# A change to a kernel

A Trainium2 kernel in raw Bass. Each change is traced through the code before it is run; then its result is given, and at the end why.

## The inputs

From the reference program:

~~~python
kernel_name = 'mk_xattn_seq_d2_seqx_r8_ae09c7'
~~~

The reference program's inputs, by name, type and shape:

~~~text
x: float32 [32, 56, 128]
ctx_1024: float32 [32, 1500, 128]
mask_BxS_bf0: bool [32, 56]
L0_xattn_sa_wqkv: float32 [128, 384]
L0_xattn_sa_wproj: float32 [128, 128]
L0_xattn_sa_bproj: float32 [128]
L0_xattn_ed_wkv: float32 [128, 256]
L0_xattn_ed_wq: float32 [128, 128]
L0_xattn_ed_wproj: float32 [128, 128]
L0_xattn_ed_bproj: float32 [128]
L0_xattn_ff_w1: float32 [128, 512]
L0_xattn_ff_b1: float32 [512]
L0_xattn_ff_w2: float32 [512, 128]
L0_xattn_ff_b2: float32 [128]
L0_xattn_ln1_g: float32 [128]
L0_xattn_ln1_b: float32 [128]
L0_xattn_ln2_g: float32 [128]
L0_xattn_ln2_b: float32 [128]
L0_xattn_ln3_g: float32 [128]
L0_xattn_ln3_b: float32 [128]
L1_xattn_Wq: float32 [128, 128]
L1_xattn_bq: float32 [128]
L1_xattn_Wk: float32 [128, 128]
L1_xattn_bk: float32 [128]
L1_xattn_Wv: float32 [128, 128]
L1_xattn_bv: float32 [128]
L1_xattn_Wo: float32 [128, 128]
L1_xattn_bo: float32 [128]
L1_xattn_ln_g: float32 [128]
L1_xattn_ln_b: float32 [128]
~~~

## The kernel

This version passes the check below. Parts that the changes do not touch are left out, as marked.

~~~python
from contextlib import ExitStack, contextmanager
import concourse.bass as bass
from concourse import mybir
from concourse.alu_op_type import AluOpType as ALU
F32 = mybir.dt.float32
F32R = mybir.dt.float32r
U8 = mybir.dt.uint8
ACT = mybir.ActivationFunctionType
AX = mybir.AxisListType
B, T, J, C, H = 32, 56, 1500, 128, 16
D = C // H
FF = 4 * C
GH = 4
G = H // GH
HT = H * T
GT = GH * T
NT = 12
JP = J // NT
JB = J // 3
SM = HT // 128
KROWS = 96 + SM
VH = D + 1
VW = 168
TOK = B * T
PT = 2 * T
NP = B // 2
NU = 8
# ... lines 28 to 33 stand in the diff
    with ExitStack() as stack:
        def sb(name, shape, dt=F32):
            return stack.enter_context(nc.sbuf_tensor(name, shape, dt))
        s = {
            "ident": sb("ident", [128, 128]),
            "head_mask": sb("head_mask", [128, H]),
            "quad_mask": sb("quad_mask", [128, GH]),
            "minus_half": sb("minus_half", [128, NT]),
            "zero_cols": sb("zero_cols", [128, 1]),
            "rows": sb("rows", [PT, 6, C]),
            "cols": sb("cols", [C, 9]),
            "bq_scaled": sb("bq_scaled", [C, 1]),
# ... lines 46 to 52 stand in the diff
        s["wq1"] = sb("wq1", [C, C])
        for layer in (0, 1):
            s[f"wk{layer}"] = sb(f"wk{layer}", [C, C])
            s[f"wv{layer}"] = sb(f"wv{layer}", [C, C])
            s[f"wo{layer}"] = sb(f"wo{layer}", [C, C])
        ps = stack.enter_context(nc.psum_tensor("ps", [128, 8, 512], F32))
        with ExitStack() as own:
            for name, shape in (("wqkv", [C, 3 * C]), ("wproj", [C, C]), ("wproj_heads", [C, GH, C]), ("w1", [C, FF]), ("w2", [C, 4, C]),
                                ("ed_wkv", [C, 2 * C]), ("b1_cols", [C, 4]), ("causal", [128, T]),
                                ("causal_low", [128, T]), ("wq0", [C, C]), ("x_all", [PT, NP, C])):
                s[name] = own.enter_context(nc.sbuf_tensor(name, shape, F32))
            s["pad"] = own.enter_context(nc.sbuf_tensor("pad", [128, NP, T], U8))
            setup(nc, s, own, ps, x, mask, w)
            with ExitStack() as inner:
                inputs = {name: inner.enter_context(nc.sbuf_tensor(name, shape, F32)) for name, shape in (
                    ("a_qT", [C, TOK]), ("a_kT", [C, B, T]), ("a_v", [T, B, C]), ("a_x_b", [PT, NP, C]))}
                with ExitStack() as own:
                    projections_and_ff(nc, s, own, ps, inputs)
                with ExitStack() as own:
                    self_attention(nc, s, own, ps, inputs)
        for layer in (0, 1):
            with ExitStack() as own:
                cross_attention(nc, s, own, ps, ctx, layer)
            with ExitStack() as own:
                after_cross(nc, s, own, ps, layer, out)
@contextmanager
def semaphores(nc, prefix, names):
    m = {n: nc.alloc_semaphore(prefix + n) for n in names}
    yield m
    nc.clear_and_free_semaphores(list(m.values()))
    nc.all_engine_barrier()
def wait_alone(eng, gates, sem, value):
    eng.wait_ge(sem, value)
    eng.sem_inc(gates, 1)
COLS = ["L0_xattn_ln1_g", "L0_xattn_ln1_b", "L0_xattn_ln2_g", "L0_xattn_ln2_b", "L0_xattn_ln3_g",
        "L0_xattn_ln3_b", "L1_xattn_bq", "L1_xattn_bk", "L1_xattn_bv"]
LN1_G, LN1_B, LN2_G, LN2_B, LN3_G, LN3_B, BQ, BK, BV = range(9)
ROWS = ["L0_xattn_sa_bproj", "L0_xattn_ed_bproj", "L0_xattn_ff_b2", "L1_xattn_bo", "L1_xattn_ln_g",
        "L1_xattn_ln_b"]
SA_B, ED_B, FF_B2, BO, LN_G, LN_B = range(6)
SCALE = [C ** -0.5, D ** -0.5]
def setup(nc, s, own, ps, x, mask, w):
    m = own.enter_context(semaphores(nc, "su_", ["loaded", "pad_zeroed", "mask_loaded", "consts", "consts_dve", "bias_ready", "folded"]))
    loaded, consts, consts_dve = m["loaded"], m["consts"], m["consts_dve"]
    bias_ready, folded = m["bias_ready"], m["folded"]
    loads = [
        (s["x_all"][:, :, :], x.rearrange("b t d -> (b t) d").rearrange("(n p) d -> p n d", p=PT)),
        (s["wqkv"][:, :], w["L0_xattn_sa_wqkv"]),
        (s["wproj"][:, :], w["L0_xattn_sa_wproj"]),
        (s["w1"][:, :], w["L0_xattn_ff_w1"]),
        (s["w2"][:, :, :], w["L0_xattn_ff_w2"].rearrange("(k p) n -> p k n", p=C)),
        (s["ed_wkv"][:, :], w["L0_xattn_ed_wkv"]),
        (s["wq0"][:, :], w["L0_xattn_ed_wq"]),
        (s["wo0"][:, :], w["L0_xattn_ed_wproj"]),
        (s["wq1"][:, :], w["L1_xattn_Wq"]),
        (s["wk1"][:, :], w["L1_xattn_Wk"]),
        (s["wv1"][:, :], w["L1_xattn_Wv"]),
        (s["wo1"][:, :], w["L1_xattn_Wo"]),
        (s["b1_cols"][:, :], w["L0_xattn_ff_b1"].rearrange("(k p) -> p k", p=C)),
    ]
    loads += [(s["cols"][:, i:i + 1], w[n].unsqueeze(1)) for i, n in enumerate(COLS)]
    loads += [(s["rows"][:, i, :], w[n].unsqueeze(0).to_broadcast([PT, C])) for i, n in enumerate(ROWS)]
    with nc.Block() as block:
        @block.sync
        def _(sp):
            with nc.allow_non_contiguous_dma("parameters as columns, once"):
                for dst, src in loads[::2]:
                    sp.dma_start(dst, src).then_inc(loaded, 16)
                sp.wait_ge(m["pad_zeroed"], 1)
                for u in range(2):
                    sp.dma_start(s["pad"][64 * u:64 * u + T, :, :],
                                 mask.rearrange("(n u) s -> u n s", u=2)[u:u + 1, :, :].to_broadcast([T, NP, T])
                                 ).then_inc(m["mask_loaded"], 16)
                sp.wait_ge(m["mask_loaded"], 32)
        @block.scalar
        def _(act):
            with nc.allow_non_contiguous_dma("parameters as columns, once"):
                for dst, src in loads[1::2]:
                    act.dma_start(dst, src).then_inc(loaded, 16)
# ... lines 132 to 164 left out
        def _(dve):
# ... lines 166 to 176 left out
            nc.vector.tensor_tensor(s["rows"][:, FF_B2, :], s["rows"][:, FF_B2, :], s["rows"][:, ED_B, :],
# ... lines 178 to 189 left out
class Counts:
# ... lines 191 to 196 left out
    def part(self, name, item, k):
# ... lines 198 to 204 left out
def projections_and_ff(nc, s, own, ps, inputs):
# ... lines 206 to 211 left out
    per = {"stat": UP, "aggr": UP, "ve_done": 1, "rstd_done": 1, "xhat_done": UP, "transposed": 1, "h1": 1,
           "h3": 1, "k_proj": 1, "q_proj": 1, "v_proj": 1, "kT": 1, "qT": 1, "v": 1, "hidden": 2, "relu": 4,
           "ff_proj": 1, "ff": 1, "gates": 1, "x_b": 1}
    m = Counts(own.enter_context(semaphores(nc, "f_", list(per))), per)
    m.give_credit(nc)
    def statistics(dve, n, u):
        dve.wait_ge(*m.done("xhat_done", n - 2))
        for p in range(UP):
            nc.vector.bn_stats(stats[u][:, p, :],
                               x_all[:, bass.ds(n * UP + p, 1), :].rearrange("p a n -> p (a n)")
                               ).then_inc(m["stat"], 1)
        wait_alone(dve, m["gates"], *m.done("stat", n))
# ... lines 224 to 227 left out
    def normalise(dve, n, u):
        dve.wait_ge(*m.done("rstd_done", n))
        dve.wait_ge(*m.done("transposed", n - 2))
        for p in range(UP):
            nc.vector.tensor_scalar(xhat[u][:, p, :], x_all[:, bass.ds(n * UP + p, 1), :].rearrange("p a n -> p (a n)"),
# ... lines 233 to 239 left out
    def read_keys(dve, n):
        dve.wait_ge(*m.done("k_proj", n))
        nc.vector.tensor_copy(inputs["a_kT"][:, bass.ds(n * UB, UB), :],
                              ps[:, 1, 0:UT].rearrange("p (b t) -> p b t", t=T)).then_inc(m["kT"], 1)
    def read_values(dve, n):
        dve.wait_ge(*m.done("v_proj", n))
        nc.vector.tensor_copy(inputs["a_v"][:, bass.ds(n * UB, UB), :],
                              ps[0:T, 3, :].rearrange("p (b n) -> p b n", n=C)).then_inc(m["v"], 1)
    def read_ff(dve, n):
        dve.wait_ge(*m.done("ff_proj", n))
        nc.vector.tensor_tensor(s["resid"][:, bass.ds(n * UP, UP), :],
                                ps[0:PT, 6, 0:UP * C].rearrange("p (a n) -> p a n", n=C),
                                s["rows"][:, FF_B2, :].unsqueeze(1).to_broadcast([PT, UP, C]), ALU.add
# ... lines 253 to 258 left out
    def add_projection_bias(pool, n):
        nc.gpsimd.tensor_tensor(x_b[:, bass.ds(n * UP, UP), :], x_all[:, bass.ds(n * UP, UP), :],
                                s["rows"][:, SA_B, :].unsqueeze(1).to_broadcast([PT, UP, C]), ALU.add
# ... lines 262 to 267 left out
    def read_queries(act, n):
        act.wait_ge(*m.done("q_proj", n))
        nc.scalar.activation(inputs["a_qT"][:, bass.ds(n * UT, UT)], ps[:, 2, 0:UT], ACT.Copy, scale=SCALE[0]
                             ).then_inc(m["qT"], 1)
    def relu(act, n, u):
        act.wait_ge(*m.done("ff_proj", n - 2))
        for k in range(4):
            if k % 2 == 0:
                act.wait_ge(*m.part("hidden", n, k // 2 + 1))
# ... lines 277 to 292 left out
    def project_values(pe, n, u):
        wait_alone(pe, m["gates"], *m.done("v", n - 1))
        for j in range(UB):
            mm = nc.tensor.matmul(ps[0:T, 3, C * j:C * j + C], h1T[u][:, T * j:T * j + T],
                                  s["wqkv"][:, 2 * C:3 * C], start=True, stop=True)
        mm.then_inc(m["v_proj"], 1)
    def project_hidden(pe, n, u):
        pe.wait_ge(*m.done("h3", n))
        for k in range(4):
            if k % 2 == 0:
                pe.wait_ge(*m.part("relu", n - 1, k + 2))
# ... lines 304 to 339 left out
    def tensor_step(pe, n, u, has):
# ... lines 341 to 344 left out
        if has(0):
            project_hidden(pe, n, u)
            project_values(pe, n, u)
# ... lines 348 to 361 left out
def run_steps(eng, step, first, looped, end, count):
    for i in range(first, looped[0]):
# ... lines 364 to 369 left out
def self_attention(nc, s, own, ps, inputs):
# ... lines 371 to 374 left out
    scores, negmax, probs = two("scores", [128, H, T]), two("negmax", [128, H]), two("probs", [128, H, T])
# ... lines 376 to 383 left out
    per = {"k_blocked": 2, "q_staged": 1, "v_staged": 1, "scored": 1, "masked": 2, "maximum": 1, "shifted": 1,
           "exped": 1, "denom_done": 1, "rden_done": 1, "p_turned": TJ, "p_read": TJ, "divided": 1, "weighed": 1,
           "weighed_read": 1, "projected": 1, "r1_done": 1, "stat": 1, "aggr": 1, "ve_done": 1,
           "rstd_done": 1, "xhat_done": 1, "transposed": 1, "h2_done": 1, "q_projected": 1, "q32_done": 1,
           "q_hi_done": 1, "q_lo_done": 1, "resid_done": 1, "gates": 1, "pe_gates": 1, "prepared": 1}
    m = Counts(own.enter_context(semaphores(nc, "a_", list(per))), per)
    m.give_credit(nc)
    def block_keys(pool, j, u):
        pool.wait_ge(*m.done("scored", j - 2))
        for w in range(2):
            nc.gpsimd.tensor_tensor(kblk[u][:, w, :, :],
                                    kT[:, bass.ds(2 * j + w, 1), :].to_broadcast([C, H, T]),
                                    s["head_mask"][:, :].unsqueeze(2).to_broadcast([C, H, T]),
                                    ALU.mult).then_inc(m["k_blocked"], 1)
    def divide(pool, j, u):
        pool.wait_ge(*m.done("rden_done", j))
        nc.gpsimd.tensor_tensor(probs[u][:, :, :], probs[u][:, :, :],
                                rden[u][:, :].unsqueeze(2).to_broadcast([128, H, T]), ALU.mult
                                ).then_inc(m["divided"], 1)
    def extend_residual(pool, j, u):
        pool.wait_ge(*m.done("r1_done", j))
        nc.gpsimd.tensor_tensor(s["resid"][:, bass.ds(j, 1), :], s["resid"][:, bass.ds(j, 1), :],
# ... lines 406 to 411 left out
    def low_queries(pool, j, u):
        pool.wait_ge(*m.done("q_hi_done", j))
        nc.gpsimd.tensor_tensor(s["q_lo"][:, bass.ds(j * PT, PT)], q32[u][:, :],
                                s["q_hi"][:, bass.ds(j * PT, PT)].bitcast(F32), ALU.subtract
# ... lines 416 to 421 left out
    def denominators(dve, j, u):
        dve.wait_ge(*m.done("exped", j))
        nc.vector.tensor_reduce(denom[u][:, :], probs[u][:, :, :], AX.X, ALU.add).then_inc(m["denom_done"], 1)
# ... lines 425 to 427 left out
    def mask_and_shift(dve, j, u):
        dve.wait_ge(*m.done("scored", j))
        dve.wait_ge(*m.done("exped", j - 2))
        for half in range(2):
            hs = slice(8 * half, 8 * half + 8)
            nc.vector.tensor_tensor(scores[u][:, hs, :], ps[:, 4 + half, 0:8 * T].rearrange("p (h t) -> p h t", t=T),
                                    bias[:, bass.ds(j, 1), :].to_broadcast([128, 8, T]), ALU.add
# ... lines 435 to 442 left out
    def residual_and_statistics(dve, j, u):
# ... lines 444 to 446 left out
        nc.vector.tensor_tensor(r1[u][:, :].unsqueeze(1), ps[0:PT, 7, 0:C].unsqueeze(1),
                                x_b[:, bass.ds(j, 1), :], ALU.add).then_inc(m["r1_done"], 1)
        dve.wait_ge(*m.done("r1_done", j))
        nc.vector.bn_stats(stats[u][:, :], r1[u][:, :]).then_inc(m["stat"], 1)
        wait_alone(dve, m["gates"], *m.done("stat", j))
# ... lines 452 to 454 left out
    def stage_queries(act, j, u):
        act.wait_ge(*m.done("scored", j - 2))
        nc.scalar.activation(q_pair[u][:, :, 0:T], qT[:, bass.ds(j * PT, PT)].rearrange("p (w t) -> p w t", t=T),
                             ACT.Copy).then_inc(m["q_staged"], 1)
    def stage_values(act, j, u):
        act.wait_ge(*m.done("weighed", j - 2))
        nc.scalar.activation(v_pair[u][:, :, :], v_all[:, bass.ds(2 * j, 2), :], ACT.Copy
                             ).then_inc(m["v_staged"], 1)
    def exponential(act, j, u):
        act.wait_ge(*m.done("shifted", j))
        nc.scalar.activation(probs[u][:, :, :], scores[u][:, :, :], ACT.Exp).then_inc(m["exped"], 1)
    def read_probabilities(act, j, u):
        act.wait_ge(*m.done("weighed", j - 2))
        for k in range(TJ):
            act.wait_ge(*m.part("p_turned", j, k + 1))
# ... lines 470 to 482 left out
    def high_queries(act, j, u):
# ... lines 484 to 487 left out
        nc.scalar.activation(s["q_hi"][:, bass.ds(j * PT, PT)], q32[u][:, :], ACT.Copy).then_inc(m["q_hi_done"], 1)
    def score(pe, j, u):
# ... lines 490 to 497 left out
        mm.then_inc(m["scored"], 1)
    def turn_probabilities(pe, j, u):
        pe.wait_ge(*m.done("divided", j))
        for k in range(TJ):
            wait_alone(pe, m["pe_gates"], *(m.part("p_read", j, k - 1) if k >= 2 else
                                            m.part("p_read", j - 1, k + TJ - 1)))
            for h in range(TH * k, TH * k + TH):
                mm = nc.tensor.transpose(ps[0:T, k % 2, 128 * (h % TH):128 * (h % TH) + 128], probs[u][:, h, :],
# ... lines 506 to 518 left out
    def weigh_values(pe, j, u):
# ... lines 520 to 522 left out
        for w in range(2):
            for g in range(G):
# ... lines 525 to 553 left out
        if has(-1):
            read_weighed(act, p - 1, 1 - u)
        if has(3):
            stage_queries(act, p + 3, 1 - u)
        if has(0):
            read_probabilities(act, p, u)
        if has(1):
            exponential(act, p + 1, 1 - u)
        if has(-2):
            gain(act, p - 2, u)
            high_queries(act, p - 2, u)
        if has(2):
            stage_values(act, p + 2, u)
    def tensor_step(pe, p, u, has):
        if has(0):
            turn_probabilities(pe, p, u)
        if has(-1):
            project_out(pe, p - 1, 1 - u)
        if has(-2):
            transpose_xhat(pe, p - 2, u)
        if has(2):
            score(pe, p + 2, u)
        if has(-2):
            project_queries(pe, p - 2, u)
        if has(0):
            weigh_values(pe, p, u)
    with nc.Block() as block:
        @block.vector
        def _(dve):
            for u in range(2):
                nc.vector.memset(q_pair[u][:, :, :], 0.0).then_inc(m["prepared"], 1)
            nc.vector.scalar_tensor_tensor(out=bias[:, :, :], in0=s["pad"][:, :, :], scalar=MASKED,
                                           in1=s["causal"][:, :].unsqueeze(1).to_broadcast([128, NP, T]),
                                           op0=ALU.mult, op1=ALU.add).then_inc(m["prepared"], 1)
    with nc.Block() as block:
        @block.vector
        def _(dve):
            run_steps(dve, vector_step, -3, (2, NP - 4), NP + 2, NP)
        @block.gpsimd
        def _(pool):
            run_steps(pool, gpsimd_step, -3, (2, NP - 4), NP + 2, NP)
        @block.scalar
        def _(act):
            run_steps(act, scalar_step, -3, (2, NP - 4), NP + 2, NP)
        @block.tensor
        def _(pe):
            run_steps(pe, tensor_step, -3, (2, NP - 4), NP + 2, NP)
def cross_attention(nc, s, own, ps, ctx, layer):
    def sb(name, shape, dt=F32):
        return own.enter_context(nc.sbuf_tensor(f"c{layer}_{name}", shape, dt))
    raw = [sb(f"raw{u}", [JP, NT, C]) for u in range(2)]
    xhat = [sb(f"xhat{u}", [JP, NT, C]) for u in range(2)] if layer == 0 else raw
    stats = sb("stats", [JP, NT, 6])
    mv = sb("mv", [JP, NT, 2])
    ve = sb("ve", [JP, NT])
    rstd = sb("rstd", [JP, NT])
    ctxT = sb("ctxT", [C, J])
    k_hi = sb("k_hi", [C, J], F32R)
    k_lo = sb("k_lo", [C, J], F32R)
# ... lines 613 to 635 stand in the diff
    AHEAD = 3 if layer == 0 else 2
    def load(sp, q, u):
        sp.dma_start(raw[u][:, :, :].rearrange("p n d -> p (n d)").unsqueeze(1),
                     ctx_rows[:, bass.ds(q, 1), :]).then_inc(m[f"loaded{u}"], 16)
    def load_ahead(sp, b, u):
        if layer == 0:
            sp.wait_ge(m["normed"], b + 2 + CREDIT["normed"])
        else:
            sp.wait_ge(m["transposed"], 3 * (b + 1) + CREDIT["transposed"])
        load(sp, b + AHEAD, (u + AHEAD) % 2)
    def copy_keys(sp, q, u, first):
        sp.wait_ge(m["k_hi_done"], 3 * (q + 1))
        sp.wait_ge(m["k_lo_done"], 3 * (q + 1))
        if not first:
            sp.wait_ge(m["scored"], 12 * (q - 1) + CREDIT["scored"])
        for part, src in enumerate((k_hi, k_lo, k_hi)):
# ... lines 652 to 663 stand in the diff
        qT = s["q_hi"][:, bass.ds(q * T, T)].bitcast(F32)
        nc.gpsimd.tensor_tensor(q_blk[u][:, :, :], qT.unsqueeze(1).to_broadcast([C, H, T]),
                                s["head_mask"][:, :].unsqueeze(2).to_broadcast([C, H, T]), ALU.mult
                                ).then_inc(m["q_blk_done"], 1)
# ... lines 668 to 677 stand in the diff
    def ones_of_values(pool, u):
        nc.gpsimd.memset(v_op[u][:, :, :], 1.0).then_inc(m["value_ones"], 1)
    def reciprocal_deviation(pool, q):
        pool.wait_ge(m["ve_done"], q + 1)
        nc.gpsimd.tensor_tensor(rstd[:, :], ve[:, :], s["minus_half"][0:JP, :], ALU.pow
                                ).then_inc(m["rstd_done"], 1)
    def normalise_first(dve):
        dve.wait_ge(m["rstd_done"], 1)
        for n in range(NT):
            xh = nc.vector.tensor_scalar(xhat[0][:, n, :], raw[0][:, n, :], mv[:, n, 0:1], rstd[:, n:n + 1],
                                         ALU.subtract, ALU.mult)
        xh.then_inc(m["normed"], 1)
    def normalise(pool, q, u, first):
        reciprocal_deviation(pool, q)
        if not first:
            pool.wait_ge(m["transposed"], 3 * (q - 1) + CREDIT["transposed"])
        nc.gpsimd.tensor_tensor(xhat[u][:, :, :], raw[u][:, :, :],
                                mv[:, :, 0:1].to_broadcast([JP, NT, C]), ALU.subtract
                                ).then_inc(m["centred"], 1)
        pool.wait_ge(m["centred"], q)
        pool.wait_ge(m["rstd_done"], q + 1)
        nc.gpsimd.tensor_tensor(xhat[u][:, :, :], xhat[u][:, :, :],
                                rstd[:, :].unsqueeze(2).to_broadcast([JP, NT, C]), ALU.mult
                                ).then_inc(m["normed"], 1)
    def row_statistics(dve, q, u, tiles):
        if tiles[0] == 0:
            dve.wait_ge(*loaded(q, u))
        for n in tiles:
            nc.vector.bn_stats(stats[:, n, :], raw[u][:, n, :]).then_inc(m["stat"], 1)
    def variances(dve, q, first):
        if not first:
            dve.wait_ge(m["normed"], q + CREDIT["normed"])
        wait_alone(dve, m["gates"], m["stat"], NT * (q + 1))
        for n in range(NT):
            nc.vector.bn_aggr(mv[:, n, :], stats[:, n, :]).then_inc(m["aggr"], 1)
        dve.wait_ge(m["aggr"], NT * (q + 1))
        nc.vector.tensor_scalar(ve[:, :], mv[:, :, 1], EPS, None, ALU.add).then_inc(m["ve_done"], 1)
    def read_ctxT(dve, q, a):
        dve.wait_ge(m["transposed"], 3 * q + a + 1 + CREDIT["transposed"])
        nc.vector.tensor_copy(ctxT[:, JB * a:JB * a + JB], ps[:, 4 + a, 0:JB]).then_inc(m["ctxT_done"], 1)
    def low_keys(dve, q, a, first):
        if a == 0 and not first:
            dve.wait_ge(m["copied"], CPY * q + CREDIT["copied"])
        dve.wait_ge(m["k_hi_done"], 3 * q + a + 1)
        nc.vector.scalar_tensor_tensor(out=k_lo[:, JB * a:JB * a + JB], in0=ps[:, 4 + a, 0:JB],
                                       scalar=k_bias, in1=k_hi[:, JB * a:JB * a + JB].bitcast(F32),
                                       op0=ALU.add, op1=ALU.subtract).then_inc(m["k_lo_done"], 1)
    def maximum(dve, q, i, first):
        dve.wait_ge(m["max_scored"], 3 * SM * q + i + 1 + CREDIT["max_scored"])
        if i == 0 and not first:
            dve.wait_ge(m["negmax_done"], q)
        nc.vector.tensor_reduce(part_max[:, i // 3, i % 3:i % 3 + 1], ps[:, 4 + i % 3, 0:JB], AX.X, ALU.max
                                ).then_inc(m["max_done"], 1)
    def join_maxima(dve, q, first):
        dve.wait_ge(m["max_done"], 3 * SM * (q + 1))
        if not first:
            dve.wait_ge(m["max_turned"], q)
        nc.vector.tensor_reduce(negmax[:, :], part_max[:, :, :], AX.X, ALU.max, negate=True
                                ).then_inc(m["negmax_done"], 1)
    def maxima_rows(dve, q, u):
        dve.wait_ge(m["max_turned"], q + 1)
        nc.vector.tensor_tensor(q_op[u][96:KROWS, :, :, :].rearrange("p g h t -> p (g h t)").rearrange(
                                    "p (a n) -> p a n", n=128),
# ... lines 741 to 755 stand in the diff
        if a == 0 and not first:
            act.wait_ge(m["copied"], CPY * q + CREDIT["copied"])
        nc.scalar.activation(k_hi[:, JB * a:JB * a + JB], ps[:, 4 + a, 0:JB], ACT.Identity, bias=k_bias
                             ).then_inc(m["k_hi_done"], 1)
    def ones_of_keys(act, u):
        nc.scalar.activation(k_op[u][96:KROWS, :, :], s["minus_half"][96:KROWS, 0:1].unsqueeze(2).to_broadcast(
                                 [SM, G, J]), ACT.Copy, scale=-2.0).then_inc(m["key_ones"], 1)
    def read_values(act, q, u, a, bank):
        act.wait_ge(m["v_projected"], 3 * q + a + 1)
        nc.scalar.activation(v_op[u][:, 4 * a:4 * a + 4, 0:H * VH].rearrange(
                                 "p n (h e) -> p n h e", e=VH)[:, :, :, 0:D],
                             ps[0:JP, bank, :].rearrange("p (b h d) -> p b h d", b=4, d=D), ACT.Copy
                             ).then_inc(m["v_read"], 1)
    def transpose_ctx(pe, q, u, first):
        pe.wait_ge(*source_ready(q, u))
        for a in range(3):
            if not first:
                pe.wait_ge(m["v_read"], 3 * (q - 1) + a + 1 + CREDIT["v_read"])
            for n in range(4 * a, 4 * a + 4):
                mm = nc.tensor.transpose(ps[:, 4 + a, JP * (n % 4):JP * (n % 4) + JP], xhat[u][:, n, :],
                                         s["ident"][0:JP, 0:JP])
            mm.then_inc(m["transposed"], 1)
    def project_keys(pe, q, a):
        pe.wait_ge(m["ctxT_done"], 3 * q + a + 1)
        nc.tensor.matmul(ps[:, 4 + a, 0:JB], wk[:, :], ctxT[:, JB * a:JB * a + JB],
                         start=True, stop=True).then_inc(m["k_projected"], 1)
    def score_for_max(pe, q, u, i):
        t, a = i // 3, i % 3
        if t == 0:
            pe.wait_ge(m["k_lo_done"], 3 * q + a + 1)
            if a == 0:
                pe.wait_ge(m["q_blk_done"], q + 1)
        else:
            pe.wait_ge(m["max_done"], 3 * SM * q + i - 2)
        rows = q_blk[u][:, :, :].rearrange("p h t -> p (h t)")[:, 128 * t:128 * t + 128]
        nc.tensor.matmul(ps[:, 4 + a, 0:JB], rows, k_hi[:, JB * a:JB * a + JB], start=True, stop=True
                         ).then_inc(m["max_scored"], 1)
    def turn_maxima(pe, q, b):
        pe.wait_ge(m["negmax_done"], q + 1)
        if b is not None:
            pe.wait_ge(m["sums_read"], b + 1 + CREDIT["sums_read"])
        nc.tensor.transpose(ps[0:SM, 7, 0:128], negmax[:, :], s["ident"][:, :]).then_inc(m["max_turned"], 1)
    def project_values(pe, q, a, bank):
        for n in range(4 * a, 4 * a + 4):
            mm = nc.tensor.matmul(ps[0:JP, bank, C * (n % 4):C * (n % 4) + C],
                                  ctxT[:, JP * n:JP * n + JP], wv[:, :], start=True, stop=True)
        mm.then_inc(m["v_projected"], 1)
    def score(pe, b, u, n):
        if n == 0:
            pe.wait_ge(m["copied"], CPY * (b + 1) + CREDIT["copied"])
            pe.wait_ge(m["q_op_done"], G * (b + 1))
            pe.wait_ge(m["max_rows"], b + 1)
        pe.wait_ge(m["exped"], NT * b + n - 1 + CREDIT["exped"])
        for g in range(G):
            mm = nc.tensor.matmul(ps[0:JP, 2 * (n % 2) + g // 2, GT * (g % 2):GT * (g % 2) + GT],
                                  k_op[u][:, g, JP * n:JP * n + JP],
                                  q_op[u][:, g, :, :].rearrange("p h t -> p (h t)"), start=True, stop=True)
        mm.then_inc(m["scored"], 1)
    def weighted_sum(pe, b, u, n):
        if n == 0:
            pe.wait_ge(m["v_read"], 3 * (b + 1) + CREDIT["v_read"])
            pe.wait_ge(m["sums_read"], b + CREDIT["sums_read"])
            pe.wait_ge(m["max_rows"], b + 1)
        pe.wait_ge(m["exped"], NT * b + n + 1 + CREDIT["exped"])
        for c0, c1, v0 in ((0, 3 * T, 0), (3 * T, 4 * T, 3 * VH)):
# ... lines 821 to 827 stand in the diff
    K_SLOTS = [[], [0, 1], [2]]
    HIGH_SLOTS = [[], [0, 1], [2]]
    EARLY_TILES, LATE_TILES = range(0, 6), range(6, NT)
    S_COUNT = [3, 2, 3, 2, 3, 2, 2, 2, 2]
    assert sum(S_COUNT) == 3 * SM and S_SLOT + len(S_COUNT) == NT
    def tensor_step(pe, b, u, prepare):
        i = 0
        for n in range(NT):
            score(pe, b, u, n)
            if prepare and n == T_SLOT:
                transpose_ctx(pe, b + 1, 1 - u, False)
            if prepare and n < len(K_SLOTS):
                for a in K_SLOTS[n]:
                    project_keys(pe, b + 1, a)
            if prepare and n >= S_SLOT:
# ... lines 843 to 857 stand in the diff
            if prepare and n < len(HIGH_SLOTS):
                for a in HIGH_SLOTS[n]:
                    high_keys(act, b + 1, a, False)
        if prepare:
            for a in range(3):
                read_values(act, b + 1, 1 - u, a, 4 + a)
    def vector_step(dve, b, u, prepare, ahead, more):
        ahead = ahead and layer == 0
        if prepare:
            for a in range(3):
                read_ctxT(dve, b + 1, a)
        if ahead:
            row_statistics(dve, b + 2, u, LATE_TILES)
        if prepare:
            for a in range(2):
                low_keys(dve, b + 1, a, False)
        if ahead:
            variances(dve, b + 2, False)
        if prepare:
            low_keys(dve, b + 1, 2, False)
# ... lines 878 to 884 stand in the diff
            row_statistics(dve, b + 3, 1 - u, EARLY_TILES)
    def gpsimd_step(pool, b, u, prepare, ahead):
        if prepare:
            block_queries(pool, b + 1, 1 - u, False)
# ... lines 889 to 899 stand in the diff
        @block.gpsimd
        def _(pool):
            for name, credit in CREDIT.items():
                if credit:
                    pool.sem_inc(m[name], credit)
    with nc.Block() as block:
        @block.sync
# ... lines 907 to 922 stand in the diff
            block_queries(pool, 0, 0, True)
            if layer == 0:
                reciprocal_deviation(pool, 0)
            expand_queries(pool, 0, 0, True)
            ones_of_values(pool, 1)
            if layer == 0:
                normalise(pool, 1, 1, True)
            with pool.Fori(0, LOOPED, 2) as b:
                for u in range(2):
                    gpsimd_step(pool, b + u, u, True, True)
            for b in TAIL:
                gpsimd_step(pool, b, b % 2, b + 1 < B, b + 2 < B)
        @block.vector
        def _(dve):
            if layer == 0:
                row_statistics(dve, 0, 0, range(NT))
                variances(dve, 0, True)
                row_statistics(dve, 1, 1, range(NT))
                normalise_first(dve)
                variances(dve, 1, False)
            for a in range(3):
                read_ctxT(dve, 0, a)
            for a in range(3):
                low_keys(dve, 0, a, True)
            for i in range(3 * SM):
                maximum(dve, 0, i, True)
            join_maxima(dve, 0, True)
# ... lines 950 to 956 stand in the diff
            for b in TAIL:
                vector_step(dve, b, b % 2, b + 1 < B, b + 2 < B, b + 3 < B)
        @block.scalar
        def _(act):
            ones_of_keys(act, 0)
            for a in range(3):
                high_keys(act, 0, a, True)
            ones_of_keys(act, 1)
            act.wait_ge(m["value_ones"], 1)
            for a in range(3):
                read_values(act, 0, 0, a, a)
            act.wait_ge(m["value_ones"], 2)
            with act.Fori(0, LOOPED, 2) as b:
                for u in range(2):
                    scalar_step(act, b + u, u, True)
            for b in TAIL:
                scalar_step(act, b, b % 2, b + 1 < B)
        @block.tensor
        def _(pe):
            transpose_ctx(pe, 0, 0, True)
            for a in range(3):
                project_keys(pe, 0, a)
            for i in range(3 * SM):
                score_for_max(pe, 0, 0, i)
                if i % 3 == 2 and i // 3 < 3:
                    project_values(pe, 0, i // 3, i // 3)
            turn_maxima(pe, 0, None)
            pe.wait_ge(m["v_read"], 3 + CREDIT["v_read"])
            pe.wait_ge(m["key_ones"], 2)
            with pe.Fori(0, LOOPED, 2) as b:
                for u in range(2):
                    tensor_step(pe, b + u, u, True)
            for b in TAIL:
                tensor_step(pe, b, b % 2, b + 1 < B)
def after_cross(nc, s, own, ps, layer, out):
    def sb(name, shape, dt=F32):
        return own.enter_context(nc.sbuf_tensor(f"p{layer}_{name}", shape, dt))
    def two(name, shape):
        return [sb(f"{name}{u}", shape) for u in range(2)]
    oT = two("oT", [128, GH, UT])
    rden = two("rden", [PT, UP, G, GH])
    ao = two("ao", [PT, UP, G, GH, D])
    aoT = two("aoT", [C, UT])
    y = two("y", [PT, UP, C])
    yT = two("yT", [C, UT])
    q32 = two("q32", [C, UT])
    stats = two("stats", [PT, UP, 6])
    mv = two("mv", [PT, UP, 2])
    ve = two("ve", [PT, UP])
    rstd = two("rstd", [PT, UP])
    yhat = two("yhat", [PT, UP, C])
    yg = two("yg", [PT, UP, C])
    yb = two("yb", [PT, UP, C])
    names = ["staged", "turned", "rden_done", "ao_done", "ao_tr", "aoT_done", "proj", "y_done", "y_kept",
             "y_tr", "yT_done", "qp", "q_store", "q_hi", "q_low", "st", "ag", "ve_done", "rs",
             "xh", "gained", "offset", "stored0", "stored1", "gates"]
    CREDIT = {"ao_done": 2 * UP, "ao_tr": 1, "proj": 1, "y_tr": 2, "y_kept": 2, "y_done": 1, "q_store": 1,
              "qp": 2, "q_low": 2, "xh": 2 * UP, "gained": 2, "offset": 2, "stored0": 16, "stored1": 16}
    m = own.enter_context(semaphores(nc, f"p{layer}_", names))
# ... lines 1016 to 1019 left out
    def value(name, k):
        return m[name], k + CREDIT.get(name, 0)
    def stage(act, i, u):
        act.wait_ge(*value("turned", UP * (i - 1)))
        nc.scalar.activation(oT[u][:, :, :], s["oT_all"][:, :, bass.ds(i * UT, UT)], ACT.Copy
                             ).then_inc(m["staged"], 1)
    def read_aoT(act, i, u, first):
        act.wait_ge(*value("ao_tr", i + 1))
        if not first:
# ... lines 1029 to 1035 left out
    def high_queries(act, i, u):
# ... lines 1037 to 1041 left out
        nc.scalar.activation(s["q_hi"][:, bass.ds(i * UT, UT)], q32[u][:, :], ACT.Copy
                             ).then_inc(m["q_hi"], 1)
    def turn_sums(pe, i, u, first):
        pe.wait_ge(*value("staged", i + 1))
        for p in range(UP):
            if not first:
# ... lines 1048 to 1075 left out
    def normalise_sums(dve, i, u, first):
        if not first:
            dve.wait_ge(*value("ao_tr", i - 1))
        for p in range(UP):
            dve.wait_ge(*value("turned", UP * i + p + 1))
            low = ps[0:PT, 2 * u + p, 0:3 * (128 + VH)].rearrange("p (k f) -> p k f", k=3)[:, :, 0:128].rearrange(
                "p k (g r) -> p k g r", g=G)
            top = ps[0:PT, 2 * u + p, 3 * 128:4 * 128].rearrange("p (g r) -> p g r", g=G)
# ... lines 1084 to 1087 left out
            nc.vector.tensor_tensor(ao[u][:, p, :, 0:3, :].rearrange("p g k d -> p k g d"),
                                    low[:, :, :, 0:D],
                                    rden[u][:, p, :, 0:3].rearrange("p g k -> p k g").unsqueeze(3).to_broadcast(
                                        [PT, 3, G, D]), ALU.mult).then_inc(m["ao_done"], 1)
            nc.vector.tensor_tensor(ao[u][:, p, :, 3, :], top[:, :, 0:D],
                                    rden[u][:, p, :, 3].unsqueeze(2).to_broadcast([PT, G, D]), ALU.mult
                                    ).then_inc(m["ao_done"], 1)
    def add_residual(dve, i, u):
# ... lines 1096 to 1101 left out
        nc.vector.tensor_tensor(y[u][:, :, :], ps[0:PT, 6, 0:UP * C].rearrange("p (a n) -> p a n", n=C),
                                s["resid"][:, bass.ds(i * UP, UP), :], ALU.add).then_inc(m["y_done"], 1)
    def low_queries(dve, i, u):
        dve.wait_ge(*value("q_hi", i + 1))
        nc.vector.tensor_tensor(s["q_lo"][:, bass.ds(i * UT, UT)], q32[u][:, :],
                                s["q_hi"][:, bass.ds(i * UT, UT)].bitcast(F32), ALU.subtract
                                ).then_inc(m["q_low"], 1)
    def variances(dve, i, u):
# ... lines 1110 to 1112 left out
        wait_alone(dve, m["gates"], *value("st", UP * (i + 1)))
# ... lines 1114 to 1123 left out
    def keep_residual(pool, i, u):
        pool.wait_ge(*value("y_done", i + 1))
        nc.gpsimd.tensor_tensor(s["resid"][:, bass.ds(i * UP, UP), :], y[u][:, :, :],
                                s["rows"][:, BO, :].unsqueeze(1).to_broadcast([PT, UP, C]), ALU.add
# ... lines 1128 to 1132 left out
    def gain_and_offset(pool, i, u):
        pool.wait_ge(*value("xh", UP * (i + 1)))
        pool.wait_ge(*value("offset", i - 1))
        nc.gpsimd.tensor_tensor(yg[u][:, :, :], yhat[u][:, :, :],
                                s["rows"][:, LN_G, :].unsqueeze(1).to_broadcast([PT, UP, C]), ALU.mult
# ... lines 1138 to 1140 left out
        nc.gpsimd.tensor_tensor(yb[u][:, :, :], yg[u][:, :, :],
                                s["rows"][:, LN_B, :].unsqueeze(1).to_broadcast([PT, UP, C]), ALU.add
# ... lines 1143 to 1177 left out
    def store(sp, i, u):
        wait_alone(sp, m["gates"], *value("offset", i + 1))
        sp.dma_start(out_pairs[:, bass.ds(i * UP, UP), :], yb[u][:, :, :]).then_inc(m[f"stored{u}"], 16)
    LOOPED = NU - 4
    TAIL = range(LOOPED, NU)
    with nc.Block() as block:
        @block.gpsimd
        def _(pool):
            for name, credit in CREDIT.items():
                pool.sem_inc(m[name], credit)
    with nc.Block() as block:
# ... lines 1189 to 1226 left out
        if layer == 1:
            @block.sync
            def _(sp):
                with sp.Fori(0, LOOPED, 2) as i:
                    for u in range(2):
                        store(sp, i + u, u)
                for i in TAIL:
                    store(sp, i, i % 2)
                for u in range(2):
                    sp.wait_ge(*value(f"stored{u}", 8 * NU))
def kernel(**inputs):
# ... lines 1238 to 1248 left out
    y = nc.dram_tensor("out_0_dram", (B, T, C), F32, kind="ExternalOutput").ap()
# ... lines 1250 to 1252 left out
~~~

## The check

Each version is built for the chip and then run in the instruction-level simulator with its race detector on. The run must end, and the outputs must be finite and agree with the reference within bounds. A version can fail by a data race, a semaphore race, a deadlock, NaN or inf, wrong values, a read of memory that it has not written, or a refusal by the build. The simulator fills memory that was never written with NaN and refuses most reads of bytes that still belong to an earlier tile. The race detector takes semaphore waits and drains, with what follows from them, as order. Queue order serves between TensorE's matmuls and transposes, except in the row-tile case below; on another engine it does not order a compute instruction's write after an earlier compute instruction's read, whatever the distance. It also counts as data races, when nothing orders them, two engines on one PSUM bank and 32-partition quadrant, reads included; two matmuls from different row tiles of one tiling mode into one bank and quadrant; and two Pool instructions in which different Q7 cores both read or both write the same 16 partitions, the cores being counted from each operand's start partition. A wait on an engine's compute instruction covers its earlier compute instructions. Most reads of SBUF or PSUM bytes last written under another tensor's name are refused, padding included.

## Change 1, to the kernel above

~~~diff
--- before.py
+++ after.py
@@ -28,6 +28,8 @@
 UT = TOK // NU
 UP = UT // PT
 UB = B // NU
+VISIT = 4
+NB = 6
 EPS = 1e-5
 MASKED = -1e30
 def build(nc, x, ctx, mask, w, out):
@@ -46,7 +48,6 @@
             "kv_bias": sb("kv_bias", [C, 2]),
             "resid": sb("resid", [PT, B // 2, C]),
             "q_hi": sb("q_hi", [C, TOK], F32R),
-            "q_parts": sb("q_parts", [96, G, TOK]),
             "oT_all": sb("oT_all", [128, GH, TOK]),
         }
         s["q_lo"] = s["oT_all"][:, GH - 1, :]
@@ -613,23 +614,26 @@
     k_op = [sb(f"k_op{u}", [KROWS, G, J], F32R) for u in range(2)]
     v_op = [sb(f"v_op{u}", [JP, NT, VW]) for u in range(2)]
     q_blk = [sb(f"q_blk{u}", [C, H, T], F32R) for u in range(2)]
+    q_parts = [sb(f"q_parts{u}", [96, G, T]) for u in range(2)]
     q_op = [sb(f"q_op{u}", [KROWS, G, GH, T], F32R) for u in range(2)]
     part_max = sb("part_max", [128, SM, 3])
     negmax = sb("negmax", [128, SM])
-    probs = [sb(f"probs{u}", [JP, HT]) for u in range(2)]
+    probs = [sb(f"probs{u}", [JP, HT]) for u in range(NB)]
     wk, wv = s[f"wk{layer}"], s[f"wv{layer}"]
     k_bias = s["kv_bias"][:, 0:1] if layer == 0 else s["cols"][:, BK:BK + 1]
-    CREDIT = {"scored": 1, "exped": 2, "summed": 2, "sums_read": 1, "transposed": 2, "v_read": 1,
+    CREDIT = {"scored": 1, "exped": 2, "summed": NB, "sums_read": 1, "transposed": 2, "v_read": 1,
               "copied": 16, "max_scored": 1, "normed": 1, "stats_read": 0}
     names = ["loaded0", "loaded1", "stat", "aggr", "ve_done", "rstd_done", "centred", "normed", "transposed", "ctxT_done",
              "k_projected", "k_hi_done", "k_lo_done", "copied", "q_blk_done", "q_op_done", "max_scored",
              "max_done", "negmax_done", "max_turned", "max_rows", "v_projected", "v_read", "scored", "exped", "summed",
-             "sums_read", "key_ones", "value_ones", "gates", "q_copied"]
+             "sums_read", "key_ones", "value_ones", "gates", "q_copied0", "q_copied1"]
     Q_COPIED = 3 * G * 16
     m = own.enter_context(semaphores(nc, f"c{layer}_", names))
     CPY = 3 * G * 16
     def loaded(q, u):
         return m[f"loaded{u}"], 8 * (q - u) + 16
+    def queries_copied(q, u):
+        return m[f"q_copied{u}"], Q_COPIED // 2 * (q - u) + Q_COPIED
     source_ready = (lambda q, u: (m["normed"], q + 1 + CREDIT["normed"])) if layer == 0 else \
                    loaded
     ctx_rows = ctx.rearrange("b (p n) d -> p b (n d)", p=JP)
@@ -652,12 +656,14 @@
             for g in range(G):
                 sp.dma_start(k_op[u][32 * part:32 * part + 32, g, :].bitcast(F32),
                              src[32 * g:32 * g + 32, :].bitcast(F32)).then_inc(m["copied"], 16)
-    def copy_queries(sp):
+    def copy_queries(sp, q, u, first):
+        if not first:
+            sp.wait_ge(m["q_op_done"], G * (q - 1))
         for part, src in enumerate((s["q_hi"], s["q_hi"], s["q_lo"])):
             for g in range(G):
-                rows = src[32 * g:32 * g + 32, :]
-                sp.dma_start(s["q_parts"][32 * part:32 * part + 32, g, :],
-                             rows if part == 2 else rows.bitcast(F32)).then_inc(m["q_copied"], 16)
+                rows = src[32 * g:32 * g + 32, bass.ds(q * T, T)]
+                sp.dma_start(q_parts[u][32 * part:32 * part + 32, g, :],
+                             rows if part == 2 else rows.bitcast(F32)).then_inc(m[f"q_copied{u}"], 16)
     def block_queries(pool, q, u, first):
         if not first:
             pool.wait_ge(m["max_scored"], 3 * SM * (q - 1) + CREDIT["max_scored"])
@@ -668,10 +674,9 @@
     def expand_queries(pool, q, u, first):
         if not first:
             pool.wait_ge(m["scored"], 12 * (q - 1) + CREDIT["scored"])
-        else:
-            pool.wait_ge(m["q_copied"], Q_COPIED)
+        pool.wait_ge(*queries_copied(q, u))
         for g in range(G):
-            parts = s["q_parts"][:, g, bass.ds(q * T, T)]
+            parts = q_parts[u][:, g, :]
             nc.gpsimd.tensor_tensor(q_op[u][0:96, g, :, :], parts.unsqueeze(1).to_broadcast([96, GH, T]),
                                     s["quad_mask"][0:96, :].unsqueeze(2).to_broadcast([96, GH, T]),
                                     ALU.mult).then_inc(m["q_op_done"], 1)
@@ -741,15 +746,16 @@
                                 ps[0:SM, 7, 0:128].unsqueeze(1).to_broadcast([SM, SM, 128]),
                                 s["ident"][0:SM, 0:SM].unsqueeze(2).to_broadcast([SM, SM, 128]),
                                 ALU.mult).then_inc(m["max_rows"], 1)
-    def read_sums(dve, b):
+    def read_sums(dve, b, u):
+        dve.wait_ge(*queries_copied(b, u))
         dve.wait_ge(m["summed"], NT * (b + 1) + CREDIT["summed"])
         nc.vector.tensor_copy(s["oT_all"][:, :, bass.ds(b * T, T)],
                               ps[:, 7, 0:GT].rearrange("p (k t) -> p k t", t=T)).then_inc(m["sums_read"], 1)
     def exponential(act, b, u, n):
         act.wait_ge(m["scored"], NT * b + n + 1 + CREDIT["scored"])
-        act.wait_ge(m["summed"], NT * b + n - 1 + CREDIT["summed"])
+        act.wait_ge(m["summed"], NT * b + n + 1 - NB + CREDIT["summed"])
         k = n % 2
-        nc.scalar.activation(probs[k][:, :].rearrange("p (a n) -> p a n", a=2),
+        nc.scalar.activation(probs[n % NB][:, :].rearrange("p (a n) -> p a n", a=2),
                              ps[0:JP, 2 * k:2 * k + 2, 0:2 * GT], ACT.Exp).then_inc(m["exped"], 1)
     def high_keys(act, q, a, first):
         act.wait_ge(m["k_projected"], 3 * q + a + 1)
@@ -821,7 +827,7 @@
             for g in range(G):
                 mm = nc.tensor.matmul(ps[32 * g:32 * g + 32, 7, c0:c1],
                                       v_op[u][:, n, GH * VH * g + v0:GH * VH * g + v0 + 32],
-                                      probs[n % 2][:, GT * g + c0:GT * g + c1],
+                                      probs[n % NB][:, GT * g + c0:GT * g + c1],
                                       start=(n == 0 and c0 == 0), stop=(n == NT - 1), skip_group_check=True)
         mm.then_inc(m["summed"], 1)
     T_SLOT, S_SLOT = 0, 3
@@ -843,15 +849,19 @@
                 for _ in range(S_COUNT[n - S_SLOT]):
                     score_for_max(pe, b + 1, 1 - u, i)
                     i += 1
-            if n >= 1:
-                weighted_sum(pe, b, u, n - 1)
-        weighted_sum(pe, b, u, NT - 1)
+            if n >= VISIT and n % VISIT == 0:
+                for past in range(n - VISIT, n):
+                    weighted_sum(pe, b, u, past)
         if prepare:
-            for a in range(3):
+            for a in range(2):
                 pe.wait_ge(m["max_done"], 3 * SM * (b + 2) - 2 + a)
                 project_values(pe, b + 1, a, 4 + a)
-                if a == 0:
-                    turn_maxima(pe, b + 1, b)
+        for past in range(NT - VISIT, NT):
+            weighted_sum(pe, b, u, past)
+        if prepare:
+            turn_maxima(pe, b + 1, b)
+            pe.wait_ge(m["max_done"], 3 * SM * (b + 2))
+            project_values(pe, b + 1, 2, 6)
     def scalar_step(act, b, u, prepare):
         for n in range(NT):
             exponential(act, b, u, n)
@@ -878,7 +888,7 @@
             for i in range(3 * SM):
                 maximum(dve, b + 1, i, False)
             join_maxima(dve, b + 1, False)
-        read_sums(dve, b)
+        read_sums(dve, b, u)
         if prepare:
             maxima_rows(dve, b + 1, 1 - u)
         if layer == 0 and more:
@@ -889,11 +899,13 @@
             expand_queries(pool, b + 1, 1 - u, False)
         if layer == 0 and ahead:
             normalise(pool, b + 2, u, False)
-    def sync_step(sp, b, u, prepare, load_next):
+    def sync_step(sp, b, u, prepare, load_next, load_queries):
         if load_next:
             load_ahead(sp, b, u)
         if prepare:
             copy_keys(sp, b + 1, 1 - u, False)
+        if load_queries:
+            copy_queries(sp, b + 2, u, False)
     LOOPED = B - 4
     TAIL = range(LOOPED, B)
     with nc.Block() as block:
@@ -907,16 +919,17 @@
         def _(sp):
             load(sp, 0, 0)
             load(sp, 1, 1)
-            copy_queries(sp)
+            copy_queries(sp, 0, 0, True)
+            copy_queries(sp, 1, 1, True)
             if layer == 0:
                 sp.wait_ge(m["normed"], 1 + CREDIT["normed"])
                 load(sp, 2, 0)
             copy_keys(sp, 0, 0, True)
             with sp.Fori(0, LOOPED, 2) as b:
                 for u in range(2):
-                    sync_step(sp, b + u, u, True, True)
+                    sync_step(sp, b + u, u, True, True, True)
             for b in TAIL:
-                sync_step(sp, b, b % 2, b + 1 < B, b + AHEAD < B)
+                sync_step(sp, b, b % 2, b + 1 < B, b + AHEAD < B, b + 2 < B)
         @block.gpsimd
         def _(pool):
             ones_of_values(pool, 0)
@@ -950,7 +963,6 @@
             maxima_rows(dve, 0, 0)
             if layer == 0:
                 row_statistics(dve, 2, 0, EARLY_TILES)
-            dve.wait_ge(m["q_copied"], Q_COPIED)
             with dve.Fori(0, LOOPED, 2) as b:
                 for u in range(2):
                     vector_step(dve, b + u, u, True, True, True)
~~~

### Trace

1. Hunks in order.
- Constants `VISIT = 4` and `NB = 6`.
- `s["q_parts"]`, [96, G, TOK], goes.
- Per layer come `q_parts[0..1]`, [96, G, T], and six `probs`. The `summed` credit becomes 6. `q_copied` splits into `q_copied0/1`, and `queries_copied` is new.
- `copy_queries` copies one batch and waits on `q_op_done`.
- `expand_queries` waits on the copy of its batch and reads `q_parts[u]`.
- `read_sums` gains the copy wait. `exponential` and `weighted_sum` index `probs[n % NB]`.
- The PE step weighs four tiles at n = 4, n = 8 and the end. Values 0 and 1 are projected before the last visit; the turn and value 2 come after it.
- `sync_step` copies queries b+2. The preamble copies batches 0 and 1. The DVE preamble wait goes.

2. Space. Removed: 4·1792·4 = 28672 bytes per partition. Added in `cross_attention`: 2·4·56·4 = 1792 for `q_parts`, and four more `probs` of 896·4, which is 14336. That stage needs 12544 bytes less, and other stages only lose the 28672. One semaphore is added. Closed.

3. Do the values of `q_copied{u}` fit? A copy issues 12 DMAs of 16, so 192. `Q_COPIED // 2 * (q - u) + Q_COPIED` gives 192 for q = 0 and q = 1, 384 for q = 2 and 3, and 96·30+192 = 3072 for q = 31. Copies with that parity number 1, 2, ..., 16, and 16·192 = 3072. In the loop, `expand_queries(pool, b + 1, 1 - u)` with u = 1 asks for an even q and index 0, so the subtraction is right.

4. Can two copies be in flight on one semaphore, so that a full count means nothing? The Trainium skill's DMA page warns of exactly this. Copy q waits `q_op_done >= G*(q-1)`. For q = 2 that is 4, the end of expand 0; for q = 16 it is 60, the end of expand 14. Expand q-2 itself waited for the whole copy q-2. Thus copy q starts only after copy q-2 has landed, and no increment of q can satisfy the wait for q-2. The same chain orders the overwrite of `q_parts[u]` after Pool's reads and after the earlier DMA's writes.

5. Who writes `q_parts[u]` before the first read? Parts 0, 1 and 2 cover rows 0-31, 32-63 and 64-95, for every g and all T columns. The read `q_parts[u][:, g, :]` takes the same 96 rows. Pool's wait now stands outside the `else`, so it is met for every q. The bytes carry this tensor's own name, and no padding is read.

6. `s["q_lo"]` is `s["oT_all"][:, GH - 1, :]`. Can `read_sums` overwrite queries not yet copied? It writes only columns b·T to b·T+T. Copy b reads these columns, and `dve.wait_ge(*queries_copied(b, u))` requires all of its 192 increments. Copies b+1 and b+2 read other columns. For DVE the wait at b may come after copy b+2 has begun, but by step 4 the value was already complete by then. The removed preamble wait is therefore replaced for each column range. `q_hi` has no writer in this stage's printed lines.

7. Copies at the ends. The preamble has 0 and 1; the loop b = 0..27 makes 2..29; the tail, with `b + 2 < B`, makes 30 and 31. Each of 0..31 once, with parity u. The source slice is a 32-partition, 56-element contiguous row at a register offset from SP, both sides 4 bytes with no cast, which HWDGE can do. `.bitcast(F32)` after `bass.ds` on `q_hi`, and `bass.ds` on `q_lo`, are forms other printed lines use too.

8. Does SP now wait in a circle? SP step b: load, keys b+1, then queries b+2 after expand b. Expand b runs in Pool step b-1 and needs copy b, issued in SP step b-2, plus the scores of batch b-2. Keys b+1 need `k_hi`/`k_lo` of b+1 from step b of PE, ACT and DVE. Those need scores of batch b, hence keys b (SP step b-1) and expand b. Everything points backwards. At b = 0, copies 0 and 1 are issued before any wait on SP. In layer 0 `load(sp, 2, 0)` waits `normed`, which DVE supplies in `normalise_first`; SP has nothing else pending that DVE needs there.

9. Ring of `probs`. `exponential` waits `summed >= 12b + n + 1 - 6 + 6`. With 6 as credit, real sums are 12b+n-5, so tile n-6 is weighed. For b = 0, n = 6 that is 1 real sum, tile 0. Across batches at n = 0, b = 1, 7 real sums mean tile 6 of batch 0, slot 0; 12 is a multiple of 6, so slots stay aligned. `read_sums` adds the same credit.

10. Does grouped weighing starve the exponentials? Score n waits for exp n-2.
- n = 0..4: exps 0..2, no sum needed. Visit n = 4 waits exp 3, free.
- n = 8: score waits exp 6, needing tile 0, weighed. Visit waits exp 7, needing tile 1, weighed.
- n = 11: score waits exp 9, needing tile 3, weighed.
- Last visit: exp 11 needs tile 5, weighed at n = 8.
Score 0 of the next batch waits exp 10. No cycle. Visits cover 0-3, 4-7 and 8-11, also when `prepare` is false.

11. PSUM. SM = 7, so there are 21 maxima per batch. Value 0 waits `max_done >= 21(b+2) - 2`, so index 18, bank 4's last, is read. Value 1 waits -1, freeing bank 5; value 2 waits the full count, freeing bank 6. DVE makes all maxima before `read_sums`, so placing values 0 and 1 ahead of the last visit does not block. Bank 7 holds the sums; values 0 and 1 go to banks 4 and 5, so nothing clears bank 7's bits between tile 0 and tile 11. `turn_maxima` comes after tile 11 and waits `sums_read` b+2 with credit 1, the read of batch b. The next tile 0 waits `max_rows`.

12. `v_op[1-u]`: does the earlier projection let ACT overwrite values still in use? `read_values` of b+1 follows `v_projected`, behind all weighing of b-1 on PE, the last reader of that buffer. Batch b's remaining tiles read `v_op[u]`. ACT reads value 2 only after its exponentials of b, and PE issues that projection before score 0 of b+1. `ctxT` is rewritten only after the later `transposed` of b+2, behind value 2 on PE. Closed.

13. Clearing at the end: copies 30 and 31 are both waited by Pool in expands 30 and 31 and again by DVE, so none is in flight.

14. The riskiest new access is the write of `oT_all` over `q_lo` while query copies continue, closed by `dve.wait_ge(*queries_copied(b, u))` together with the `q_op_done` wait on SP. No fault stands; what remains is how the builder takes many register-offset SBUF DMAs on SP. The forecast is a pass.

Verdict before the run: it passes the check (chance of passing: 85 in 100).

### Result

The version passed the check. It also gave the right result on a Trainium2 chip.

## Why change 1 passed

A near version failed with a semaphore race:

~~~text
SemaphoreRace: Pool (I-2569) waits for semaphore $130 c0_q_copied >= 192, which can be met by SP (I-2254) (incremented it to 16), SP (I-2255) (incremented it to 32), SP (I-2256) (incremented it to 48), SP (I-2257) (incremented it to 64), SP (I-2258) (incremented it to 80), SP (I-2259) (incremented it to 96), SP (I-2260) (incremented it to 112), SP (I-2261) (incremented it to 128), SP (I-2262) (incremented it to 144), SP (I-2263) (incremented it to 160), SP (I-2264) (incremented it to 176), SP (I-2265) (incremented it to 192) and also by SP (I-2257) (incremented it to 64), SP (I-2258) (incremented it to 80), SP (I-2259) (incremented it to 96), SP (I-2260) (incremented it to 112), SP (I-2261)  [cut]
~~~

From that version to this one:

~~~diff
--- before.py
+++ after.py
@@ -627,5 +627,5 @@
              "k_projected", "k_hi_done", "k_lo_done", "copied", "q_blk_done", "q_op_done", "max_scored",
              "max_done", "negmax_done", "max_turned", "max_rows", "v_projected", "v_read", "scored", "exped", "summed",
-             "sums_read", "key_ones", "value_ones", "gates", "q_copied"]
+             "sums_read", "key_ones", "value_ones", "gates", "q_copied0", "q_copied1"]
     Q_COPIED = 3 * G * 16
     m = own.enter_context(semaphores(nc, f"c{layer}_", names))
@@ -633,4 +633,6 @@
     def loaded(q, u):
         return m[f"loaded{u}"], 8 * (q - u) + 16
+    def queries_copied(q, u):
+        return m[f"q_copied{u}"], Q_COPIED // 2 * (q - u) + Q_COPIED
     source_ready = (lambda q, u: (m["normed"], q + 1 + CREDIT["normed"])) if layer == 0 else \
                    loaded
@@ -662,5 +664,5 @@
                 rows = src[32 * g:32 * g + 32, bass.ds(q * T, T)]
                 sp.dma_start(q_parts[u][32 * part:32 * part + 32, g, :],
-                             rows if part == 2 else rows.bitcast(F32)).then_inc(m["q_copied"], 16)
+                             rows if part == 2 else rows.bitcast(F32)).then_inc(m[f"q_copied{u}"], 16)
     def block_queries(pool, q, u, first):
         if not first:
@@ -673,5 +675,5 @@
         if not first:
             pool.wait_ge(m["scored"], 12 * (q - 1) + CREDIT["scored"])
-        pool.wait_ge(m["q_copied"], Q_COPIED * (q + 1))
+        pool.wait_ge(*queries_copied(q, u))
         for g in range(G):
             parts = q_parts[u][:, g, :]
@@ -745,6 +747,6 @@
                                 s["ident"][0:SM, 0:SM].unsqueeze(2).to_broadcast([SM, SM, 128]),
                                 ALU.mult).then_inc(m["max_rows"], 1)
-    def read_sums(dve, b):
-        dve.wait_ge(m["q_copied"], Q_COPIED * (b + 1))
+    def read_sums(dve, b, u):
+        dve.wait_ge(*queries_copied(b, u))
         dve.wait_ge(m["summed"], NT * (b + 1) + CREDIT["summed"])
         nc.vector.tensor_copy(s["oT_all"][:, :, bass.ds(b * T, T)],
@@ -887,5 +889,5 @@
                 maximum(dve, b + 1, i, False)
             join_maxima(dve, b + 1, False)
-        read_sums(dve, b)
+        read_sums(dve, b, u)
         if prepare:
             maxima_rows(dve, b + 1, 1 - u)
~~~

The easiest place to break is the count that says a query copy has landed. The preamble issues `copy_queries(sp, 0, 0, True)` and `copy_queries(sp, 1, 1, True)` back to back, 12 DMAs each, with no wait between.

In the near version all 24 raised `q_copied`. The message says Pool's wait for 192 could be met by I-2254 to I-2265, and also by a set starting at I-2257. The list is cut; the other set is likely part of copy 0 plus early DMAs of copy 1. Then 192 does not prove that batch 0's queries are in `q_parts[0]`. The Trainium skill's DMA page states the rule: DMAs complete in no fixed order, and two in flight on one semaphore can fill each other's count.

Here `.then_inc(m[f"q_copied{u}"], 16)` splits the counts by parity, and `queries_copied` asks 192 for q = 0 and 1, 384 for q = 2 and 3. Within one parity, `sp.wait_ge(m["q_op_done"], G * (q - 1))` holds copy q until expand q-2 is done, and that expand waited for the whole of copy q-2. So copies q and q+1 may be in flight together, but never q and q+2. The wait on `queries_copied(b, u)` in `read_sums(dve, b, u)` keeps the write of `oT_all` from overwriting `q_lo` columns not yet copied.

The trace in hindsight. Step 4 decided it: it asked whether two copies can be in flight on one semaphore and closed that through the `q_op_done` wait. Step 3's values recount correctly, up to 3072 for q = 31, and step 6 closes the overwrite of `q_lo`. One statement is too wide. Step 10: "exps 0..2, no sum needed" holds only for b = 0; for b >= 1, exponential 2 needs 12b - 3 real sums, tile 8 of the batch before. Likewise "exp 3, free" holds only for b = 0; after that exponential 3 needs tile 9 of the batch before. PE issued those earlier, so its finding of no cycle stands. The result settles step 14's doubt about register-offset DMAs on SP: the build took them, and the chip run gave the right result.

To carry over. When one bulk DMA copy is split into per-batch copies, check which copies can be in flight together. Where a wait is to prove one of those alone, each needs its own semaphore, and the next copy on a semaphore must be ordered after the wait for the full count of the one before, or after the increments which that wait counts.
